# A change to a kernel

A Trainium2 kernel in raw Bass. Each change is traced through the code before it is run; then its result is given, and at the end why.

## The inputs

From the reference program:

~~~python
kernel_name = 'mk_conv_preact_d4_conv_nchw16_0a193b'
~~~

The reference program's inputs, by name, type and shape:

~~~text
x: float32 [8, 16, 128, 128]
L0_conv_w_attn: float32 [144, 48]
L0_conv_w_attn_proj: float32 [48, 48]
L0_conv_w_fc: float32 [192, 48]
L0_conv_w_fc_proj: float32 [48, 192]
L0_conv_conv_w: float32 [16, 48]
L0_conv_conv_b: float32 [16]
L1_conv_Wc: float32 [16, 16]
L1_conv_bc: float32 [16]
L1_conv_W1: float32 [16, 16]
L1_conv_b1: float32 [16]
L1_conv_W2: float32 [16, 16]
L1_conv_b2: float32 [16]
L1_conv_W3: float32 [16, 16]
L1_conv_b3: float32 [16]
L1_conv_W4: float32 [16, 16]
L1_conv_b4: float32 [16]
L2_conv_A: float32 [16, 16, 9, 6]
L2_conv_Bc: float32 [16, 16, 9, 4]
L3_conv_base_weight: float32 [16, 16, 9, 9]
L3_conv_spline_weight: float32 [16, 16, 9, 9, 8]
L3_conv_spline_scaler: float32 [16, 16, 9, 9]
L3_conv_bias_weight: float32 [16]
~~~

## The kernel

This version passes the check below. Parts that the changes do not touch are left out, as marked.

~~~python
import concourse.bass as bass
from concourse import mybir
from contextlib import ExitStack
F32 = mybir.dt.float32
BF16 = mybir.dt.bfloat16
I32 = mybir.dt.int32
ALU = mybir.AluOpType
ACT = mybir.ActivationFunctionType
AX = mybir.AxisListType
P = 128
NB, C, H, W = 8, 16, 128, 128
HW = H * W
GN_EPS = 1e-5
PW = W + 1
SUB = 509
# ... lines 16 to 18 left out
SUP = NSUB * SUB
NSUP = LINE // SUP
SLOTS = 3
# ... lines 22 to 24 left out
AROUND = [n for n in range(9) if n != CENTER]
X_PARTS = [0, 0, 0, 1, 1, 2]
A_PARTS = [0, 1, 2, 0, 1, 0]
DEG = 5
CG = 4
NCG = C // CG
KROWS = len(X_PARTS) * CG * DEG + 3
# ... lines 32 to 36 left out
        self.engine, self.sem, self.n = engine, sem, 0
# ... lines 38 to 41 left out
class Norm:
    CHUNKS = 32
    def __init__(self, nc, ctx, tag):
        def sb(name, shape):
            return ctx.enter_context(nc.sbuf_tensor(f"{tag}_{name}", shape, F32))
# ... lines 47 to 57 left out
        self.sums = ctx.enter_context(nc.psum_tensor(f"{tag}_sums", [P, 2], F32))
# ... lines 59 to 96 left out
EMB = 3 * C
SETS = 2
# ... lines 99 to 102 left out
TW = CW + 2
# ... lines 104 to 110 left out
T_WIDTHS = (3, 3, 2, 2)
# ... lines 112 to 114 left out
        self.first, self.attn, self.ahead, self.mlp, self.out = kind
# ... lines 116 to 119 left out
        self.last = pair * NCHUNK + t - 2
# ... lines 121 to 132 left out
        at, n = {"first": 0}, sizes[-1] if self.first else 0
# ... lines 134 to 150 left out
def norm0(nc, x, pair, g0):
    ROWS = 32
    with ExitStack() as ctx:
        def sb(name, shape, dt=F32):
            return ctx.enter_context(nc.sbuf_tensor(name, shape, dt))
        def sem(name):
            return ctx.enter_context(nc.semaphore(name))
        norm = Norm(nc, ctx, "n0")
        X = sb("n0_x", [P, HW])
        G = sb("n0_g", [P, H, W + 2])
# ... lines 161 to 189 left out
def layer0(nc, io, g0, x1):
    with ExitStack() as ctx:
        def sb(name, shape, dt=F32):
            return ctx.enter_context(nc.sbuf_tensor(name, shape, dt))
        def ps(name, shape):
            return ctx.enter_context(nc.psum_tensor(name, shape, F32))
        def sem(name):
            return ctx.enter_context(nc.semaphore(name))
# ... lines 198 to 206 left out
        TB = sb("a_tb", [P, F2, W + 2])
# ... lines 208 to 219 left out
        G = sb("a_g", [P, 2, 3, 512])
# ... lines 221 to 229 left out
        w_in, cent_made, w_ready = sem("a_w_in"), sem("a_cent_made"), sem("a_w_ready")
# ... lines 231 to 243 left out
        with nc.Block() as block:
# ... lines 245 to 248 left out
            def _(sp):
# ... lines 250 to 252 left out
                at = 0
# ... lines 254 to 256 left out
                for pair in range(NPAIR):
                    if pair:
                        sp.wait_ge(n1, pair * NCHUNK * 5)
                    for s in range(SETS):
                        rows = g0[(pair * SETS + s) * C:(pair * SETS + s + 1) * C]
                        for i in range(3):
                            to = TB[:, s * EMB + i * C:s * EMB + (i + 1) * C, :]
                            lo, hi = max(0, 1 - i), min(H, H + 1 - i)
# ... lines 265 to 281 left out
            def _(pe):
# ... lines 283 to 286 left out
                for m in range(3):
                    last = t_.matmul(cps[:, 1, m * F2:(m + 1) * F2], raw[:, F2 + m * P:F2 + (m + 1) * P], center,
# ... lines 289 to 291 left out
                def transposes(src, first, n, base, k):
                    pe.wait_ge(t_read, base + k + 1)
                    for j in range(n):
                        last = t_.transpose(tps[0:F2, k % 2, j * P:(j + 1) * P], src[:, first + j, :], ident[:])
# ... lines 296 to 298 left out
                def body(p):
# ... lines 300 to 316 left out
                    if p.out:
# ... lines 318 to 322 left out
                        for g in range(2):
# ... lines 324 to 326 left out
                            for j in range(4):
                                last = t_.matmul(cps[:, c % 2, j * 32:(j + 1) * 32], zT[:, g * 4 + j, :], wconv[:],
                                                 start=True, stop=True)
                            last.then_inc(c_made, 1)
                    if p.mlp:
                        for g in range(6):
# ... lines 333 to 337 left out
                            for j in range(4):
                                for m, lo, hi in ((1, 0, F2), (0, 0, EMB), (2, EMB, F2)):
                                    last = t_.matmul(cps[:, c % 2, j * F2 + lo:j * F2 + hi], G[:, g % 2, m, j * P:(j + 1) * P],
                                                     wfp[:, m, lo:hi], start=m == 1, stop=m == 2, skip_group_check=True)
                            last.then_inc(c_made, 1)
                    if p.attn:
# ... lines 344 to 349 left out
                        for g in range(6):
# ... lines 351 to 353 left out
                            for j in range(4):
                                last = t_.matmul(cps[:, c % 2, j * F2:(j + 1) * F2], yT[:, g // 2, (g % 2) * 4 + j, :], wproj[:],
# ... lines 356 to 375 left out
            def query_key(engine, d):
                lo, m = max(0, -d), TW - abs(d)
# ... lines 378 to 380 left out
            def _(dve):
# ... lines 382 to 427 left out
                def norm_out(p):
# ... lines 429 to 432 left out
                    dve.wait_ge(n3_r, p.last + 1)
# ... lines 434 to 437 left out
                def scores(p):
# ... lines 439 to 442 left out
                    for n, d in enumerate((-1, 0, 1, -2, 2)):
# ... lines 444 to 449 left out
                        lo, m = max(0, -d), TW - abs(d)
# ... lines 451 to 470 left out
                def values(p, d):
                    k = p.chunk
                    for e in range(3):
# ... lines 474 to 476 left out
                        v.tensor_tensor(out, val, a, ALU.mult).then_inc(val_v, 1)
# ... lines 478 to 495 left out
                def body(p):
# ... lines 497 to 526 left out
                    if p.first:
                        dve.wait_ge(xb_in, p.pair * (SETS * 16) + SETS * 16)
                        v.tensor_tensor(XB[:], XB[:], cbias[:].unsqueeze(2).broadcast_to([P, SETS * C, W]), ALU.add).then_inc(xb_ready, 1)
# ... lines 530 to 536 left out
            def _(pool):
                g_ = nc.gpsimd
                def body(p):
# ... lines 540 to 544 left out
                    for d in (-2, 2):
                        query_key(g_, d).then_inc(sc_p, 1)
                    for d in range(3):
                        y = PR[:, 3 * d, :]
                        for e in (1, 2):
# ... lines 550 to 552 left out
                            g_.tensor_tensor(y, y, PR[:, 3 * d + e, :], ALU.add).then_inc(val_p, 1)
                steps(pool, body)
            @block.scalar
            def _(act):
                s_ = nc.scalar
# ... lines 558 to 561 left out
                def inverse_std(var, r, sem_):
                    s_.activation(r, var, ACT.Abs_reciprocal_sqrt, bias=eps[:], scale=1.0 / EMB).then_inc(sem_, 1)
                def read_t(p, name, g, out, n):
                    k = p.t_at[name] + g
                    act.wait_ge(t_made, p.t_base + k + 1)
                    s_.activation(out, tps[0:F2, k % 2, 0:n * P].rearrange("f (w h) -> f w h", h=P), ACT.Copy).then_inc(t_read, 1)
                def gelu(p, g):
                    kb = p.behind
                    act.wait_ge(c_made, p.c_base + (p.c_at["mlp"] + g - 1 if g >= 2 else 0))
                    for m in range(3):
                        n = g * 3 + m
                        act.wait_ge(f_made, kb * 18 + n + 1)
                        s_.activation(G[:, g % 2, m, :], fps[:, n % 2, :], ACT.Gelu).then_inc(f_read, 1)
                def square_tokens(k, parity):
                    act.wait_ge(n1, k * 5 + 3)
                    s_.activation(hA[:], Tc[:, parity], ACT.Square).then_inc(n1_sq, 1)
# ... lines 578 to 580 left out
                def read_qkv(k, ws):
                    for w in ws:
                        act.wait_ge(q_made, k * TW + w + 1)
                        s_.activation(QKV[:, w, :], qps[:, w % 2, 0:3 * F2], ACT.Copy).then_inc(q_read, 1)
                def read_tokens(p, name, g):
                    at, n = sum(T_WIDTHS[:g]), T_WIDTHS[g]
                    read_t(p, name, g, hAT[:, at:at + n, :], n)
                def square_residual(p, d):
                    act.wait_ge(c_read, p.c_base + p.c_at["proj"] + 2 * d + 2 + 2)
                    s_.activation(hB[:, d], x1c[:, d], ACT.Square).then_inc(n2_sq, 1)
                def square_out(p, d):
                    act.wait_ge(c_read, p.c_base + p.c_at["mlp"] + 6 + 2)
                    s_.activation(squares()[:, d * CW:(d + 1) * CW, :], x2c[:, d], ACT.Square).then_inc(n3_sq, 1)
                def body(p):
# ... lines 595 to 608 left out
                    if p.out:
                        act.wait_ge(n3, p.last * 4 + 1)
# ... lines 611 to 623 left out
                    if p.attn:
                        act.wait_ge(soft, k * 9 + 6)
                        s_.activation(At[:], At[:], ACT.Exp, scale=float(HEAD) ** -0.5).then_inc(soft_exp, 1)
# ... lines 627 to 649 left out
def layer1(nc, x1, x2, pw, pair, w1):
    TILE = 1024
    NT = HW // TILE
    LOADS = 8
    with ExitStack() as ctx:
        def sb(name, shape, dt=F32):
            return ctx.enter_context(nc.sbuf_tensor(name, shape, dt))
        def sem(name):
            return ctx.enter_context(nc.semaphore(name))
        X = sb("l1_x", [P, HW])
        with ExitStack() as ctx1:
            def sb1(name, shape, dt=F32):
                return ctx1.enter_context(nc.sbuf_tensor(name, shape, dt))
            norm = Norm(nc, ctx1, "n1")
            G = sb1("l1_g", [P, HW])
# ... lines 665 to 673 left out
            fps = ctx1.enter_context(nc.psum_tensor("l1_fps", [P, 2, 132], F32))
            gps = ctx1.enter_context(nc.psum_tensor("l1_gps", [P, 2, 2, 512], F32))
            ops = ctx1.enter_context(nc.psum_tensor("l1_ops", [P, 2, 512], F32))
            x_in = [sem(f"l1_x_in{k}") for k in range(LOADS)]
            w_in = sem("l1_w_in")
# ... lines 679 to 692 left out
            with nc.Block() as block:
                @block.sync
                def _(sp):
# ... lines 696 to 699 left out
                    sp.dma_start(mats[:], w1[0]).then_inc(w_in, 16)
                    sp.dma_start(vecs[:], w1[1]).then_inc(w_in, 16)
# ... lines 702 to 707 left out
                def _(dve):
# ... lines 709 to 720 left out
                    dve.wait_ge(w_in, 32)
                    for m in range(2):
                        last = v.tensor_scalar(scaled[:, m, :], mats[:, 2 + m, :], stat[:, 4 + m:5 + m], None, ALU.mult)
                    last.then_inc(scaled_ready, 1)
# ... lines 725 to 727 left out
                    v.tensor_scalar(G[:], X[:], norm.rstd[:], norm.shift[:], ALU.mult, ALU.add).then_inc(g_ready, 1)
                    with dve.Fori(0, NT // 2) as it:
                        for j in range(2):
                            at = it * (2 * TILE) + j * TILE
# ... lines 732 to 735 left out
                            v.tensor_tensor(mix[:, j, :], gate[:, j, 0, :], G[:, bass.ds(at, TILE)],
                                            ALU.mult).then_inc(mix_ready, 1)
# ... lines 738 to 742 left out
                def _(pe):
# ... lines 744 to 746 left out
                    for m in range(2):
                        t.matmul(fps[:, m, 0:P], mats[:, m, :], scaled[:, m, :], start=True, stop=True)
                        last = t.matmul(fps[:, m, P:P + 1], scaled[:, m, :], vecs[:, m:m + 1], start=True, stop=True)
                    last.then_inc(fold_made, 1)
                    pe.wait_ge(g_ready, 1)
                    with pe.Fori(0, NT // 2) as it:
                        for j in range(2):
                            at = it * (2 * TILE) + j * TILE
                            for m in range(2):
                                pe.wait_ge(tanh_done, it * 4 + j * 2 + m + 2)
                                for q in range(2):
                                    last = t.matmul(gps[:, m, q, :], fold[:, m, :], G[:, bass.ds(at + q * 512, 512)],
                                                    start=True, stop=True)
                                last.then_inc(pre_made, 1)
                            pe.wait_ge(mix_ready, it * 2 + j + 1 + 2)
                            for q in range(2):
                                last = t.matmul(ops[:, q, :], mats[:, 4, :], mix[:, j, q * 512:(q + 1) * 512],
                                                start=True, stop=True)
                            last.then_inc(out_made, 1)
# ... lines 766 to 781 left out
def powers(nc, ctx, X, pw, pair):
    CH = SUB
    NCH = IMG // CH
    BUF = 3
    STORES = 3 * DEG
    with ExitStack() as ctx2:
        def sb(name, shape, dt=F32):
            return ctx2.enter_context(nc.sbuf_tensor(name, shape, dt))
        def sem(name):
            return ctx2.enter_context(nc.semaphore(name))
# ... lines 792 to 796 left out
        lo = sb("pw_lo", [P, BUF, DEG, CH], BF16)
        rest = sb("pw_rest", [P, DEG, CH])
        chain = sem("pw_chain")
        zeroed = sem("pw_zeroed")
# ... lines 801 to 807 left out
        with nc.Block() as block:
# ... lines 809 to 824 left out
            def _(pool):
                nc.gpsimd.memset(GP[:], 0.0).then_inc(zeroed, 1)
            @block.vector
            def _(dve):
# ... lines 829 to 831 left out
                dve.wait_ge(zeroed, 1)
                v.tensor_scalar(image_rows(GP), X[:].rearrange("p (h w) -> p h w", w=W), norm.rstd[:], norm.shift[:],
                                ALU.mult, ALU.add).then_inc(padded, 1)
                dve.wait_ge(padded, 1)
                with dve.Fori(0, NCH // BUF) as it:
                  for u in range(BUF):
# ... lines 838 to 840 left out
                    for i, (a, b) in enumerate(((0, 0), (1, 0), (1, 1), (3, 0))):
                        v.tensor_tensor(up[:, i, :], of[a], of[b], ALU.mult).then_inc(up_ready, 1)
# ... lines 843 to 847 left out
                    for i in range(DEG):
                        dve.wait_ge(mid_ready, k * DEG + i + 1)
                        v.tensor_tensor(lo[:, u, i, :], rest[:, i, :], mid[:, u, i, :], ALU.subtract).then_inc(lo_ready, 1)
# ... lines 851 to 855 left out
            def _(act):
# ... lines 857 to 859 left out
                with act.Fori(0, NCH // BUF) as it:
                  for u in range(BUF):
                    k = it * BUF + u
                    act.wait_ge(stored[u], it * (STORES * 16) + 16)
                    for i in range(DEG):
# ... lines 865 to 867 left out
                        s.activation(hi[:, u, i, :], src, ACT.Copy).then_inc(hi_ready, 1)
                    for i in range(DEG):
                        act.wait_ge(rest_ready, k * DEG + i + 1)
                        s.activation(mid[:, u, i, :], rest[:, i, :], ACT.Copy).then_inc(mid_ready, 1)
NPP = len(AROUND) // 2
NPAIRED = NCG * NPP
# ... lines 874 to 877 left out
Q_BANKS, P_BANKS, A_RING, R_RING = 2, 3, 18, 9
# ... lines 879 to 893 left out
def layer2(nc, pw, l2w, out2):
# ... lines 895 to 898 left out
    with ExitStack() as ctx:
        def sb(name, shape, dt=F32):
            return ctx.enter_context(nc.sbuf_tensor(name, shape, dt))
        def sem(name):
            return ctx.enter_context(nc.semaphore(name))
        wst = sb("l2_wst", [KROWS, 2, wcols], BF16)
        with ExitStack() as ctx0:
            raw = ctx0.enter_context(nc.sbuf_tensor("l2_raw", [KROWS, 2, wcols], F32))
            part = ctx0.enter_context(nc.sbuf_tensor("l2_part", [KROWS, wcols], BF16))
            total = ctx0.enter_context(nc.sbuf_tensor("l2_total", [KROWS, wcols], F32))
            mask = ctx0.enter_context(nc.sbuf_tensor("l2_mask", [KROWS, 3], F32))
            w_in = sem("l2_w_in")
            wchain = sem("l2_wchain")
            with nc.Block() as block:
                @block.sync
                def _(sp):
                    for k in range(2):
                        sp.dma_start(raw[:, k, :], l2w[k]).then_inc(w_in, 16)
                    sp.dma_start(mask[:], l2w[2]).then_inc(w_in, 16)
                @block.vector
                def _(dve):
                    v = nc.vector
                    link = Chain(dve, wchain)
                    dve.wait_ge(w_in, 48)
                    for k in range(2):
                        link(v.tensor_copy(part[:], raw[:, k, :]))
                        link(v.tensor_scalar(total[:], part[:], mask[:, 0:1], None, ALU.mult))
                        for m in (1, 2):
                            link(v.tensor_tensor(raw[:, k, :], raw[:, k, :], part[:], ALU.subtract))
                            link(v.tensor_copy(part[:], raw[:, k, :]))
                            link(v.scalar_tensor_tensor(total[:], part[:], mask[:, m:m + 1], total[:], ALU.mult, ALU.add))
                        link(v.tensor_copy(wst[:, k, :], total[:]))
        sums = sb("l2_sums", [P, 2, 32])
        pick = sb("l2_pick", [P, len(AROUND), 32])
# ... lines 933 to 935 left out
        S = sb("l2_s", [P, SLOTS, SUP])
        O = sb("l2_o", [P, 2, SUB])
        qps = ctx.enter_context(nc.psum_tensor("l2_qps", [P, Q_BANKS, 512], F32))
        pps = ctx.enter_context(nc.psum_tensor("l2_pps", [P, P_BANKS, 512], F32))
        sps = ctx.enter_context(nc.psum_tensor("l2_sps", [P, 512], F32))
        ops = ctx.enter_context(nc.psum_tensor("l2_ops", [P, 2, 512], F32))
# ... lines 942 to 952 left out
        o_made = sem("l2_o_made")
# ... lines 954 to 965 left out
        with nc.Block() as block:
            @block.sync
            def _(sp):
                sp.dma_start(sums[:], l2w[3]).then_inc(c_in, 16)
                sp.dma_start(pick[:], l2w[4]).then_inc(c_in, 16)
# ... lines 971 to 973 left out
                def load(g, u, made):
                    sp.wait_ge(p_made, made)
                    rows = 0
                    for x_part, times in ((0, 3), (1, 2), (2, 1)):
                        for r in range(times):
                            for cg in range(NCG):
                                src = pw[x_part, cg * CG:(cg + 1) * CG, :, bass.ds(g * SUP, SUP)].rearrange("c i n -> (c i) n")
                                sp.dma_start(mv[rows:rows + CG * DEG, u, cg, :], src).then_inc(mv_in[u], 16)
                            rows += CG * DEG
                def load_supertile(g, u):
                    load(g, u % SLOTS, (g + 1) * (NBLK * NSUB))
                def store(n, bank):
                    sp.wait_ge(o_copied, n + 1 + 1)
                    for j in range(NSUB):
                        sp.dma_start(out2[:, bass.ds(n * SUP + j * SUB, SUB)], O[32 * j:32 * j + C, bank, :]).then_inc(stored[bank], 16)
# ... lines 989 to 1003 left out
            def _(pool):
                g = nc.gpsimd
                g.memset(mv[:], 1.0).then_inc(cleared, 1)
                g.memset(S[:], 0.0).then_inc(cleared, 1)
                g.memset(O[:], 0.0).then_inc(cleared, 1)
                pool.wait_ge(cleared, 3)
                def step(it, s):
                    m = s - LAG_SQ
                    if m >= 0 and m % 2 == 0 and m % NBLK in sq_pool:
                        a = A[:, m % A_RING:m % A_RING + 2, :]
                        pool.wait_ge(root_done, it * STEPS + m + 2)
                        g.tensor_tensor(a, a, a, ALU.mult).then_inc(sq_p, 2)
                run_steps(pool, step)
            @block.tensor
            def _(pe):
                t = nc.tensor
                def product(k, s, out):
                    sub, n = divmod(s, NBLK)
# ... lines 1022 to 1025 left out
                    for cg in (2 * (n - NPAIRED), 2 * (n - NPAIRED) + 1):
                        at = NPAIRED * P + cg * P
                        last = t.matmul(out, wst[:, k, at:at + P], x[:, cg, cols],
                                        start=cg % 2 == 0, stop=cg % 2 == 1)
                    return last
                def shifted_sum(k, bank, slot):
                    for j in range(NSUB):
                        a = 0
                        while a < SUB:
# ... lines 1035 to 1037 left out
                            last = t.matmul(ops[32 * j:32 * j + 32, bank, a:a + n], pick[:, k, :],
                                            S[:, (slot + where) % SLOTS, src:src + n],
                                            start=False, stop=k == len(AROUND) - 1, skip_group_check=True)
                            a += n
                    if k == len(AROUND) - 1:
                        last.then_inc(o_made, 1)
# ... lines 1044 to 1047 left out
                for j in range(NSUB):
                    t.matmul(ops[32 * j:32 * j + 32, 1, 0:SUB], sums[:, 0, :], S[:, 2, 0:SUB], start=True, stop=False,
                             skip_group_check=True)
                def step(it, s):
                    sub, n = divmod(s, NBLK)
# ... lines 1053 to 1059 left out
                    if m >= 0:
                        pe.wait_ge(mul_done, it * STEPS + m - P_BANKS + 1 + A_RING)
                        product(0, m, pps[:, m % P_BANKS, 0:SUB]).then_inc(p_made, 1)
# ... lines 1063 to 1065 left out
                    sub, n = divmod(m, NBLK)
                    u, j = divmod(sub, NSUB)
                    if n < NPAIRED and n % NPP == NPP - 1:
# ... lines 1069 to 1071 left out
                        for pp in range(NPP):
                            last = t.matmul(sps[32 * pp:32 * pp + 32, 0:SUB], sums[:, 0, :],
                                            R[:, (m - NPP + 1 + pp) % R_RING, :], start=n == NPP - 1,
                                            stop=n == NPAIRED - 1, skip_group_check=True)
                        last.then_inc(summed, NPP)
                    if n >= NPAIRED:
# ... lines 1078 to 1080 left out
                        t.matmul(ops[32 * j:32 * j + 32, u % 2, 0:SUB], sums[:, 1, :], R[:, m % R_RING, :],
                                 start=n == NPAIRED, stop=False, skip_group_check=True).then_inc(summed, 1)
                    k, odd = divmod(m % (NBLK * NSUB) - SHIFT_FROM, SHIFT_EVERY)
# ... lines 1084 to 1092 left out
            def _(dve):
                v = nc.vector
                dve.sem_inc(mul_done, A_RING)
                def step(it, s):
# ... lines 1097 to 1102 left out
                    if m >= 0 and m % 2 == 0 and m % NBLK in SQ_DVE:
                        a = A[:, m % A_RING:m % A_RING + 2, :]
                        dve.wait_ge(root_done, it * STEPS + m + 2)
                        v.tensor_tensor(a, a, a, ALU.mult).then_inc(sq_v, 2)
                    m = s - LAG_MUL
                    if m >= 0:
# ... lines 1109 to 1111 left out
                        v.tensor_tensor(R[:, m % R_RING, :], pps[:, m % P_BANKS, 0:SUB], A[:, m % A_RING, :],
                                        ALU.mult).then_inc(mul_done, 1)
                run_steps(dve, step)
            @block.scalar
            def _(act):
                s_ = nc.scalar
                act.sem_inc(s_copied, 1)
                act.sem_inc(o_copied, 1)
                def copy_out(bank, n, done):
                    act.wait_ge(o_made, n + 1)
                    act.wait_ge(stored[bank], done + 16)
                    s_.activation(O[:, bank, :], ops[:, bank, 0:SUB], ACT.Copy).then_inc(o_copied, 1)
                act.wait_ge(cleared, 3)
                def step(it, s):
                    if s % NBLK in abs_act:
                        act.wait_ge(q_made, it * STEPS + s + 1)
                        act.wait_ge(mul_done, it * STEPS + s + 1)
                        s_.activation(A[:, s % A_RING, :], qps[:, s % Q_BANKS, 0:SUB], ACT.Abs).then_inc(abs_a, 1)
                    m = s - LAG_ROOT
                    if m >= 0 and m % 2 == 0:
# ... lines 1132 to 1134 left out
                        s_.activation(a, a, ACT.Abs_reciprocal_sqrt, bias=1.0).then_inc(root_done, 2)
                    m = s - LAG_COPY
                    if m < 0:
                        return
                    sub, n = divmod(m, NBLK)
                    u, j = divmod(sub, NSUB)
                    if n == NPAIRED - 1:
                        act.wait_ge(summed, it * STEPS + m + 1 + R_RING)
                        s_.activation(S[:, u % SLOTS, j * SUB:(j + 1) * SUB], sps[:, 0:SUB], ACT.Copy).then_inc(s_copied, 1)
                    if m % (NBLK * NSUB) == COPY_OUT:
                        copy_out((u + 1) % 2, it * BODY + u, (it * (BODY // 2) + u // 2) * (NSUB * 16))
                run_steps(act, step)
                copy_out(1, NSUP, NSUP // 2 * NSUB * 16)
SPLINE = 8
GRID_STEP = 2.0 / 5
QW = W + 2
CROWS = 4
CHN = CROWS * QW
NCK = (H + 2 + CROWS - 1) // CROWS
# ... lines 1154 to 1160 stand in the diff
        def sb(name, shape, dt=F32):
            return ctx.enter_context(nc.sbuf_tensor(name, shape, dt))
# ... lines 1163 to 1173 stand in the diff
            PIECES = 8
            ROWS = H // PIECES
            norm = Norm(nc, ctx1, "n3")
            Y = sb1("l3_y", [P, 3, ROWS * PW])
            G = sb1("l3_g", [P, NCK * CROWS, QW])
            sw = sb1("l3_sw", [P, 9, 9, C])
            scaler = sb1("l3_scaler", [P, 9, 9, C])
            bw = sb1("l3_bw", [P, 9, 9, C])
            x_in = [sem(f"l3_x_in{k}") for k in range(PIECES)]
            w_in = sem("l3_w_in")
            added, chain = sem("l3_added"), sem("l3_chain")
            zeroed, g_ready, g_stored = sem("l3_zeroed"), sem("l3_g_ready"), sem("l3_g_stored")
            with nc.Block() as block:
                @block.sync
                def _(sp):
                    for k in range(PIECES):
                        n = HW // PIECES
                        sp.dma_start(X[:, k * n:(k + 1) * n], x2[:, k * n:(k + 1) * n]).then_inc(x_in[k], 16)
                        if k >= 3:
                            sp.wait_ge(added, k - 2)
                        at = SUP + PW + k * ROWS * PW
                        rows = out2[:, SUP:].rearrange("c (b n) -> b c n", b=NB)[:, :, at - SUP:at - SUP + ROWS * PW]
                        sp.dma_start(Y[:, k % 3, :], rows).then_inc(x_in[k], 16)
# ... lines 1197 to 1203 stand in the diff
                        lo = k * ROWS // CROWS
                        hi = lo + ROWS // CROWS if k < PIECES - 1 else NCK
                        for j in range(QUAD):
                            to = g3[lo:hi, :, :, j, :].rearrange("k e c n -> (e c) k n")
                            src = G[32 * j:32 * j + 32, lo * CROWS:hi * CROWS, :].rearrange("p (k r) w -> p k (r w)", r=CROWS)
                            sp.dma_start(to, src).then_inc(g_stored, 16)
                    sp.wait_ge(g_stored, PIECES * QUAD * 16)
                @block.gpsimd
# ... lines 1212 to 1217 stand in the diff
                    g.memset(G[:, 1:H + 1, W + 1:], 0.0).then_inc(zeroed, 1)
                @block.vector
                def _(dve):
                    v = nc.vector
                    link = Chain(dve, chain)
                    def piece_in(e, k):
                        p, part = divmod(k, norm.CHUNKS // PIECES)
                        if part:
                            return
                        e.wait_ge(x_in[p], 32)
                        n = HW // PIECES
                        xk = X[:, p * n:(p + 1) * n].rearrange("p (h w) -> p h w", w=W)
                        yk = Y[:, p % 3, :].rearrange("p (h w) -> p h w", w=PW)[:, :, 1:1 + W]
# ... lines 1231 to 1248 stand in the diff
                                        norm.rstd[:], norm.shift[:], ALU.mult, ALU.add).then_inc(g_ready, 1)
                @block.tensor
                def _(pe):
                    norm.tensor_part(pe)
                @block.scalar
# ... lines 1254 to 1272 stand in the diff
        with nc.Block() as block:
            @block.sync
            def _(sp):
                def store(k):
                    sp.wait_ge(o_done, k + 1)
                    sp.dma_start(outv[:, k * 512:(k + 1) * 512], X[:, k * 512:(k + 1) * 512]).then_inc(stored, 16)
# ... lines 1279 to 1291 stand in the diff
                    store(k)
                sp.wait_ge(stored, NOUT * 16)
            @block.scalar
            def _(act):
                s_ = nc.scalar
                def distance(n):
                    x = gx[:, n % GX, :]
# ... lines 1299 to 1308 stand in the diff
                    if n + 1 < NUNIT:
                        distance(n + 1)
                    if n >= 2:
                        act.wait_ge(bases, n - 1)
# ... lines 1313 to 1321 stand in the diff
                def slopes(n):
                    x = gx[:, n % GX, :]
                    dve.wait_ge(v_done, n + 1)
                    if n >= 2:
                        dve.wait_ge(a3_done, n - 1)
                    v.tensor_scalar(na[:, n % 2, :], x, 2.0, 0.0, ALU.subtract, ALU.min).then_inc(na_done, 1)
                    dve.wait_ge(na_done, n + 1)
                    v.tensor_scalar(x, x, 1.0, 0.0, ALU.subtract, ALU.min).then_inc(nb_done, 1)
                def finish(k):
                    x = X[:, k * 512:(k + 1) * 512]
                    dve.wait_ge(o_made, k + 1)
                    v.scalar_tensor_tensor(x, ops[:, k % 2, :], cbias[:], x, ALU.add, ALU.add).then_inc(o_done, 1)
                slopes(0)
                for n in range(NUNIT):
                    k, e = divmod(n, PARITY)
                    if n + 1 < NUNIT:
                        slopes(n + 1)
                    dve.wait_ge(a2_done, n + 1)
# ... lines 1340 to 1349 stand in the diff
                g_ = nc.gpsimd
                for n in range(NUNIT):
                    k, e = divmod(n, PARITY)
# ... lines 1353 to 1398 stand in the diff
        return nc.dram_tensor(name, shape, dt, kind="Internal").ap()
    x1 = dram("x1", (P, HW))
    x2 = dram("x2", (P, HW))
    pw = dram("pw", (3, C, DEG, LINE), BF16)
    out2 = dram("out2", (C, SUP + LINE))
    g3 = dram("g3", (NCK, PARITY, C, QUAD, CHN))
    x = io["x"].rearrange("b c h w -> (b c) (h w)")
    if 0 in stages:
        g0 = dram("g0", (P, H, W + 2))
        norm0(nc, x, io["pair"], g0)
        layer0(nc, io, g0, x1)
    if 1 in stages:
        layer1(nc, x1 if 0 in stages else x, x2, pw, io["pair"], (io["w1_mats"], io["w1_vecs"]))
    if 2 in stages:
# ... lines 1413 to 1419 stand in the diff
    def diagonal(m, times):
        rows, cols = m.shape
        full = np.zeros((times * rows, times * cols), m.dtype)
        for k in range(times):
            full[k * rows:(k + 1) * rows, k * cols:(k + 1) * cols] = m
        return full
    a = {k: np.ascontiguousarray(v) for k, v in inputs.items()}
    f32 = np.float32
    got = {"x": a["x"]}
    got["pair"] = diagonal(np.full((2, 2), 0.5, f32), P // 2)
    wa = a["L0_conv_w_attn"]
    order = np.array([c * 3 + i for i in range(3) for c in range(C)])
    qkv = np.zeros((2, 48, 3, 2, 48), f32)
    for s in range(2):
        for k in range(3):
            qkv[s, :, k, s, :] = wa[k * 48:(k + 1) * 48][:, order].T
    got["w0_qkv"] = qkv.reshape(96, 288)
    got["w0_proj"] = diagonal(a["L0_conv_w_attn_proj"][order], 2)
    fc = np.zeros((2, 48, 2, 192), f32)
    for s in range(2):
        fc[s, :, s, :] = a["L0_conv_w_fc"][:, order].T
    got["w0_fc"] = fc.reshape(96, 384)
    got["w0_fc_proj"] = diagonal(a["L0_conv_w_fc_proj"][order], 2)
    got["w0_conv"] = diagonal(a["L0_conv_conv_w"][:, order].T, 2)
    got["w0_bias"] = np.ascontiguousarray(np.broadcast_to(np.tile(a["L0_conv_conv_b"], 2), (P, 2 * C)))
    got["ident"] = np.eye(P, dtype=f32)
    got["w0_center"] = diagonal((np.eye(48) - 1.0 / 48).astype(f32), 2)
    got["w1_mats"] = np.ascontiguousarray(np.stack(
        [diagonal(a["L1_conv_" + n], NB) for n in ("Wc", "W1")]
        + [diagonal(a["L1_conv_" + n].T, NB) for n in ("W2", "W3", "W4")], axis=1))
    got["w1_vecs"] = np.ascontiguousarray(np.stack([np.tile(a["L1_conv_" + n], NB) for n in ("bc", "b1", "b2", "b3", "b4")], axis=1))
    for name, src in (("w2_p", a["L2_conv_A"]), ("w2_q", a["L2_conv_Bc"])):
        full = np.zeros((C, C, 9, DEG + 1), f32)
# ... lines 1453 to 1455 left out
        paired = np.zeros((KROWS, NCG, NPP, CG, 2, C), f32)
        centre = np.zeros((KROWS, NCG, 8, C), f32)
        for cg in range(NCG):
            for c in range(CG):
                w = full[:, cg * CG + c]
                for j in range(len(X_PARTS)):
                    rows = slice(j * CG * DEG + c * DEG, j * CG * DEG + (c + 1) * DEG)
                    for k, p in enumerate(AROUND):
                        paired[rows, cg, k // 2, c, k % 2, :] = w[:, p, 1:].T
                    centre[rows, cg, (cg % 2) * CG + c, :] = w[:, CENTER, 1:].T
                for k, p in enumerate(AROUND):
                    paired[-3:, cg, k // 2, c, k % 2, :] = w[:, p, 0]
                centre[-3:, cg, (cg % 2) * CG + c, :] = w[:, CENTER, 0]
        got[name] = np.ascontiguousarray(np.concatenate([paired.reshape(KROWS, -1), centre.reshape(KROWS, -1)], axis=1))
    mask = np.zeros((KROWS, 3), f32)
    for j, part in enumerate(A_PARTS):
        mask[j * CG * DEG:(j + 1) * CG * DEG, part] = 1
    mask[-3:] = np.eye(3)
    got["w2_mask"] = mask
    sums = np.zeros((P, 2, 32), f32)
    sums[np.arange(P), 0, np.arange(P) % 32] = 1
    sums[np.arange(P), 1, np.arange(P) % C] = 1
    got["w2_sums"] = sums
    pick = np.zeros((P, len(AROUND), 32), f32)
    pick[np.arange(P), np.arange(P) // C, np.arange(P) % C] = 1
    got["w2_pick"] = pick
    sw = a["L3_conv_spline_weight"].transpose(4, 1, 2, 3, 0)
    got["w3_spline"] = np.ascontiguousarray(sw.reshape(P, 9, 9, C))
    sc = a["L3_conv_spline_scaler"].transpose(1, 2, 3, 0)
# ... lines 1485 to 1491 stand in the diff
def kernel(**inputs):
    import numpy as np
    import concourse.bacc as bacc
    from concourse.bass_utils import run_bass_kernel_spmd
    nc = bacc.Bacc("TRN2", target_bir_lowering=False, num_devices=1)
    arrays = lay_out(inputs)
    io = {k: nc.dram_tensor(f"in_{k}", v.shape, mybir.dt.from_np(v.dtype), kind="ExternalInput").ap() for k, v in arrays.items()}
    io["out"] = nc.dram_tensor("out_x", (NB, C, H, W), F32, kind="ExternalOutput").ap()
    build(nc, io)
    r = run_bass_kernel_spmd(nc, [{f"in_{k}": v for k, v in arrays.items()}], core_ids=[0])
    return r.results[0]["out_x"]
~~~

## The check

Each version is built for the chip and then run in the instruction-level simulator with its race detector on. The run must end, and the outputs must be finite and agree with the reference within bounds. A version can fail by a data race, a semaphore race, a deadlock, NaN or inf, wrong values, a read of memory that it has not written, or a refusal by the build. The simulator fills memory that was never written with NaN and refuses most reads of bytes that still belong to an earlier tile.

## Change 1, to the kernel above

~~~diff
--- before.py
+++ after.py
@@ -1154,7 +1154,8 @@
 NOUT = H // CROWS
 PARITY, QUAD = 2, NB // 2
 UNIT = QUAD * CHN
-GX, BSLOTS = 3, 3
+GX, BSLOTS, PSLOTS, PBANKS = 3, 2, 3, 6
+HALF = 2
 assert QUAD * 32 == P and NCK == NOUT + 1
 def layer3(nc, x2, out2, pair, l3w, g3, out):
     with ExitStack() as ctx:
@@ -1163,11 +1164,12 @@
         def sem(name):
             return ctx.enter_context(nc.semaphore(name))
         X = sb("l3_x", [P, HW])
-        wsp = sb("l3_wsp", [P, PARITY, 9, 32])
-        wba = sb("l3_wba", [P, 9, NB, C])
+        wsp = sb("l3_wsp", [P, 3, 64])
+        wba = sb("l3_wba", [P, 2, 3, QUAD, C])
+        pick = sb("l3_pick", [P, 3, 32])
         place = sb("l3_place", [P, 1])
         cbias = sb("l3_cbias", [P, 1])
-        mask = sb("l3_mask", [P, NB])
+        mask = sb("l3_mask", [P, QUAD])
         with ExitStack() as ctx1:
             def sb1(name, shape, dt=F32):
                 return ctx1.enter_context(nc.sbuf_tensor(name, shape, dt))
@@ -1197,7 +1199,7 @@
                         if k == 1:
                             norm.sync_part(sp, pair)
                             for t, src in ((sw, l3w[0]), (scaler, l3w[1]), (bw, l3w[2]), (place, l3w[3]), (cbias, l3w[4]),
-                                           (mask, l3w[5])):
+                                           (mask, l3w[5]), (pick, l3w[6])):
                                 sp.dma_start(t[:], src).then_inc(w_in, 16)
                     for k in range(PIECES):
                         sp.wait_ge(g_ready, k + 1)
@@ -1212,6 +1214,7 @@
                 def _(pool):
                     g = nc.gpsimd
                     g.memset(wsp[:], 0.0).then_inc(zeroed, 1)
+                    g.memset(wba[:], 0.0).then_inc(zeroed, 1)
                     g.memset(G[:, 0, :], 0.0).then_inc(zeroed, 1)
                     g.memset(G[:, H + 1:, :], 0.0).then_inc(zeroed, 1)
                     g.memset(G[:, 1:H + 1, 0:1], 0.0).then_inc(zeroed, 1)
@@ -1231,18 +1234,20 @@
                         v.tensor_tensor(xk, xk, yk, ALU.add).then_inc(added, 1)
                         e.wait_ge(added, p + 1)
                         if p == 3:
-                            e.wait_ge(w_in, 6 * 16)
-                            e.wait_ge(zeroed, 1)
+                            e.wait_ge(w_in, 7 * 16)
+                            e.wait_ge(zeroed, 2)
                             link(v.tensor_tensor(sw[:], sw[:], scaler[:], ALU.mult))
                             link(v.tensor_reduce(scaler[:, 0, :, :], sw[:].rearrange("p m n f -> p n f m"), AX.X, ALU.add))
-                            for e_ in range(PARITY):
-                                v.tensor_scalar(wsp[:, e_, :, C * e_:C * e_ + C], scaler[:, 0, :, :], 1.0 / 6, None, ALU.mult)
+                            for dy in range(3):
+                                v.tensor_scalar(wsp[:, :, C * dy:C * dy + C], scaler[:, 0, 3 * dy:3 * dy + 3, :], 1.0 / 6, None, ALU.mult)
                             link(v.tensor_reduce(sw[:, 0, :, :], bw[:].rearrange("p m n f -> p n f m"), AX.X, ALU.add))
-                            for b in range(NB):
-                                last = v.tensor_scalar(wba[:, :, b, :], sw[:, 0, :, :], mask[:, b:b + 1], None, ALU.mult)
+                            for lo, both, dy in ((0, 0, 0), (64, 0, 1), (0, 1, 2)):
+                                for b in range(QUAD):
+                                    last = v.tensor_scalar(wba[lo:lo + 64, both, :, b, :], sw[lo:lo + 64, 0, 3 * dy:3 * dy + 3, :],
+                                                           mask[lo:lo + 64, b:b + 1], None, ALU.mult)
                             link(last)
                     norm.vector_part(dve, link, lambda k, n: X[:, k * n:(k + 1) * n], piece_in)
-                    dve.wait_ge(zeroed, 5)
+                    dve.wait_ge(zeroed, 6)
                     x3 = X[:].rearrange("p (h w) -> p h w", w=W)
                     for k in range(PIECES):
                         v.tensor_scalar(G[:, 1 + k * ROWS:1 + (k + 1) * ROWS, 1:1 + W], x3[:, k * ROWS:(k + 1) * ROWS, :],
@@ -1254,19 +1259,22 @@
                 def _(act):
                     norm.scalar_part(act)
         gx = sb("l3_gx", [P, GX, UNIT])
-        gs = sb("l3_gs", [P, 2, CHN])
-        S = sb("l3_s", [P, BSLOTS, CHN])
+        gs = sb("l3_gs", [P, HALF, CHN])
+        S = sb("l3_s", [P, PSLOTS, HALF, CHN])
         na = sb("l3_na", [P, 2, UNIT])
         a2 = sb("l3_a2", [P, 2, UNIT])
-        b2 = sb("l3_b2", [P, 2, UNIT])
+        b2 = sb("l3_b2", [P, UNIT])
         B = sb("l3_bases", [P, PARITY, QUAD, BSLOTS * CHN])
+        planes = sb("l3_planes", [P, QUAD, PSLOTS * CROWS, W])
+        pps = ctx.enter_context(nc.psum_tensor("l3_pps", [P, PBANKS, 512], F32))
         ops = ctx.enter_context(nc.psum_tensor("l3_ops", [P, 2, 512], F32))
         gx_in = [sem(f"l3_gx_in{k}") for k in range(GX)]
-        gs_in = [sem(f"l3_gs_in{k}") for k in range(2)]
+        gs_in = sem("l3_gs_in")
         v_done, silu_done = sem("l3_v_done"), sem("l3_silu_done")
         na_done, nb_done = sem("l3_na_done"), sem("l3_nb_done")
         a2_done, b2_done = sem("l3_a2_done"), sem("l3_b2_done")
         a3_done, b3_done, bases = sem("l3_a3_done"), sem("l3_b3_done"), sem("l3_bases_ready")
+        plane_made, plane_kept = sem("l3_plane_made"), sem("l3_plane_kept")
         o_made, o_done, stored = sem("l3_o_made"), sem("l3_o_done"), sem("l3_o_stored")
         NUNIT = NCK * PARITY
         outv = out.rearrange("b c h w -> (b c) (h w)")
@@ -1279,13 +1287,19 @@
                 for n in range(NUNIT):
                     k, e = divmod(n, PARITY)
                     if n >= GX:
-                        sp.wait_ge(b3_done, n - GX + 1)
+                        sp.wait_ge(bases, n - GX + 1)
                     src = g3[k, e].rearrange("c j n -> c (j n)").unsqueeze(0).broadcast_to([SPLINE, C, UNIT])
                     sp.dma_start(gx[:, n % GX, :], src).then_inc(gx_in[n % GX], 16)
                     if e == 0:
-                        if k >= 2:
-                            sp.wait_ge(silu_done, k - 1)
-                        sp.dma_start(gs[:, k % 2, :], g3[k].rearrange("e c j n -> j (e c) n")).then_inc(gs_in[k % 2], 16)
+                        if k:
+                            sp.wait_ge(silu_done, k)
+                        for h in range(HALF):
+                            rows = g3[k].rearrange("e c j n -> j (e c) n")[2 * h:2 * h + 2]
+                            sp.dma_start(gs[0:64, h, :], rows).then_inc(gs_in, 16)
+                            sp.dma_start(gs[64:P, h, 0:CHN - QW], rows[:, :, QW:]).then_inc(gs_in, 16)
+                            if k + 1 < NCK:
+                                below = g3[k + 1].rearrange("e c j n -> j (e c) n")[2 * h:2 * h + 2, :, 0:QW]
+                                sp.dma_start(gs[64:P, h, CHN - QW:], below).then_inc(gs_in, 16)
                     elif k >= 4:
                         store(k - 4)
                 for k in range(NCK - 4, NOUT):
@@ -1299,10 +1313,18 @@
                     act.wait_ge(gx_in[n % GX], (n // GX + 1) * 16)
                     s_.activation(x, x, ACT.Abs, bias=place[:], scale=1.0 / GRID_STEP).then_inc(v_done, 1)
                 def silu(k):
-                    act.wait_ge(gs_in[k % 2], (k // 2 + 1) * 16)
-                    if k >= BSLOTS:
-                        act.wait_ge(o_made, k - BSLOTS + 1)
-                    s_.activation(S[:, k % BSLOTS, :], gs[:, k % 2, :], ACT.Silu).then_inc(silu_done, 1)
+                    pieces = (k + 1) * 6 if k + 1 < NCK else k * 6 + 4
+                    act.wait_ge(gs_in, pieces * 16)
+                    if k >= PSLOTS:
+                        act.wait_ge(o_made, k - PSLOTS + 1)
+                    s_.activation(S[:, k % PSLOTS, :, :], gs[:], ACT.Silu).then_inc(silu_done, 1)
+                def keep(k, j):
+                    act.wait_ge(plane_made, k * QUAD + j + 1)
+                    if k >= PSLOTS:
+                        act.wait_ge(o_made, k - PSLOTS + 1)
+                    at = k % PSLOTS * CROWS
+                    s_.activation(planes[:, j, at:at + CROWS, :], pps[:, (k * QUAD + j) % PBANKS, :].rearrange("p (r w) -> p r w", w=W),
+                                  ACT.Copy).then_inc(plane_kept, 1)
                 distance(0)
                 for n in range(NUNIT):
                     k, e = divmod(n, PARITY)
@@ -1313,9 +1335,17 @@
                     act.wait_ge(na_done, n + 1)
                     s_.activation(a2[:, n % 2, :], na[:, n % 2, :], ACT.Square).then_inc(a2_done, 1)
                     act.wait_ge(nb_done, n + 1)
-                    s_.activation(b2[:, n % 2, :], gx[:, n % GX, :], ACT.Square, scale=2.0).then_inc(b2_done, 1)
-                    if e == 0:
+                    if n:
+                        act.wait_ge(b3_done, n)
+                    s_.activation(b2[:], gx[:, n % GX, :], ACT.Square, scale=2.0).then_inc(b2_done, 1)
+                    if n >= 3:
+                        for j in (0, 1) if e else (2, 3):
+                            keep((n - 3) // PARITY, j)
+                    if e == 1:
                         silu(k)
+                for n in range(NUNIT, NUNIT + 3):
+                    for j in (0, 1) if n % PARITY else (2, 3):
+                        keep((n - 3) // PARITY, j)
             @block.vector
             def _(dve):
                 v = nc.vector
@@ -1340,10 +1370,10 @@
                     v.tensor_tensor(a2[:, n % 2, :], a2[:, n % 2, :], na[:, n % 2, :], ALU.mult).then_inc(a3_done, 1)
                     dve.wait_ge(b2_done, n + 1)
                     dve.wait_ge(nb_done, n + 1)
-                    v.tensor_tensor(b2[:, n % 2, :], b2[:, n % 2, :], gx[:, n % GX, :], ALU.mult).then_inc(b3_done, 1)
-                    if e == 0 and k >= BSLOTS:
-                        finish(k - BSLOTS)
-                for k in range(NCK - BSLOTS, NOUT):
+                    v.tensor_tensor(gx[:, n % GX, :], b2[:], gx[:, n % GX, :], ALU.mult).then_inc(b3_done, 1)
+                    if e == 1 and k >= 3:
+                        finish(k - 3)
+                for k in range(NCK - 3, NOUT):
                     finish(k)
             @block.gpsimd
             def _(pool):
@@ -1353,46 +1383,66 @@
                     pool.wait_ge(a3_done, n + 1)
                     pool.wait_ge(b3_done, n + 1)
                     if e == 0 and k >= BSLOTS:
-                        pool.wait_ge(o_made, k - BSLOTS + 1)
+                        pool.wait_ge(plane_made, (k - BSLOTS + 1) * QUAD)
                     at = k % BSLOTS * CHN
-                    g_.tensor_tensor(B[:, e, :, at:at + CHN], b2[:, n % 2, :].rearrange("p (j n) -> p j n", j=QUAD),
+                    g_.tensor_tensor(B[:, e, :, at:at + CHN], gx[:, n % GX, :].rearrange("p (j n) -> p j n", j=QUAD),
                                      a2[:, n % 2, :].rearrange("p (j n) -> p j n", j=QUAD), ALU.subtract).then_inc(bases, 1)
             @block.tensor
             def _(pe):
                 t = nc.tensor
                 def pieces(k, dy):
-                    row = k % BSLOTS * CROWS + dy
-                    ring = BSLOTS * CROWS
+                    row = k % PSLOTS * CROWS + dy
+                    ring = PSLOTS * CROWS
                     if row >= ring:
                         return [(0, CROWS, row - ring)]
                     if row + CROWS <= ring:
                         return [(0, CROWS, row)]
                     return [(0, ring - row, row), (ring - row, row + CROWS - ring, 0)]
-                for k in range(NOUT):
+                def multiply(k):
+                    pe.wait_ge(bases, PARITY * (k + 1))
+                    at = k % BSLOTS * CHN
+                    for j in range(QUAD):
+                        m = k * QUAD + j
+                        if m >= PBANKS:
+                            pe.wait_ge(plane_kept, m - PBANKS + 1)
+                        for dx in range(3):
+                            for e in range(PARITY):
+                                x = B[:, e, j, at:at + CHN].rearrange("p (r w) -> p r w", w=QW)[:, :, dx:dx + W]
+                                last = t.matmul(pps[64 * e:64 * e + 64, m % PBANKS, :].rearrange("p (r w) -> p r w", w=W), wsp[:, dx, :],
+                                                x, start=dx == 0, stop=dx == 2, skip_group_check=True)
+                        last.then_inc(plane_made, 1)
+                def gather(k):
                     bank = ops[:, k % 2, :]
                     rows_out = bank.rearrange("p (r w) -> p r w", w=W)
                     if k >= 2:
                         pe.wait_ge(o_done, k - 1)
                     pe.wait_ge(silu_done, k + 2)
-                    silu = S[:].rearrange("p k (r w) -> p (k r) w", w=QW)
-                    first = True
+                    silu = S[:].rearrange("p k h (r w) -> p k h r w", w=QW)
+                    for both, dy in ((0, 0), (1, 2)):
+                        for to, n, row in pieces(k, dy):
+                            slots = [(to, n, row)]
+                            if row % CROWS + n > CROWS:
+                                cut = CROWS - row % CROWS
+                                slots = [(to, cut, row), (to + cut, n - cut, row + cut)]
+                            for to_, n_, row_ in slots:
+                                slot, r = divmod(row_, CROWS)
+                                for dx in range(3):
+                                    for h in range(HALF):
+                                        t.matmul(rows_out[64 * h:64 * h + 64, to_:to_ + n_, :],
+                                                 wba[:, both, dx, :, :].rearrange("p b f -> p (b f)"),
+                                                 silu[:, slot, h, r:r + n_, dx:dx + W], start=both == 0 and dx == 0, stop=False,
+                                                 skip_group_check=True)
+                    pe.wait_ge(plane_kept, (k + 2) * QUAD)
                     for dy in range(3):
                         for to, n, row in pieces(k, dy):
-                            for dx in range(3):
-                                t.matmul(rows_out[:, to:to + n, :], wba[:, 3 * dy + dx, :, :].rearrange("p b f -> p (b f)"),
-                                         silu[:, row:row + n, dx:dx + W], start=first, stop=False, skip_group_check=True)
-                                first = False
-                    for e in range(PARITY):
-                        pe.wait_ge(bases, PARITY * (k + 1) + e + 1)
-                        base = B[:, e].rearrange("p j (r w) -> p j r w", w=QW)
-                        for dy in range(3):
-                            for to, n, row in pieces(k, dy):
-                                for dx in range(3):
-                                    for j in range(QUAD):
-                                        last = t.matmul(rows_out[32 * j:32 * j + 32, to:to + n, :], wsp[:, e, 3 * dy + dx, :],
-                                                        base[:, j, row:row + n, dx:dx + W], start=False,
-                                                        stop=e == 1 and dy == 2 and dx == 2, skip_group_check=True)
+                            for j in range(QUAD):
+                                last = t.matmul(rows_out[32 * j:32 * j + 32, to:to + n, :], pick[:, dy, :],
+                                                planes[:, j, row:row + n, :], start=False, stop=dy == 2, skip_group_check=True)
                     last.then_inc(o_made, 1)
+                multiply(0)
+                for k in range(NOUT):
+                    multiply(k + 1)
+                    gather(k)
 def build(nc, io, stages=(0, 1, 2, 3)):
     nc.disable_value_cache = True
     def dram(name, shape, dt=F32):
@@ -1413,7 +1463,7 @@
         layer2(nc, pw, (io["w2_p"], io["w2_q"], io["w2_mask"], io["w2_sums"], io["w2_pick"]), out2)
     if 3 in stages:
         layer3(nc, x2, out2, io["pair"],
-               (io["w3_spline"], io["w3_scaler"], io["w3_base"], io["w3_place"], io["w3_bias"], io["w3_mask"]),
+               (io["w3_spline"], io["w3_scaler"], io["w3_base"], io["w3_place"], io["w3_bias"], io["w3_mask"], io["w3_pick"]),
                g3, io["out"])
 def lay_out(inputs):
     import numpy as np
@@ -1485,7 +1535,12 @@
     got["w3_scaler"] = np.ascontiguousarray(np.broadcast_to(sc, (SPLINE,) + sc.shape).reshape(P, 9, 9, C))
     bw = a["L3_conv_base_weight"].transpose(1, 2, 3, 0)
     got["w3_base"] = np.ascontiguousarray(np.broadcast_to(bw, (NB,) + bw.shape).reshape(P, 9, 9, C))
-    got["w3_mask"] = np.repeat(np.eye(NB, dtype=f32), C, axis=0)
+    got["w3_mask"] = np.tile(np.repeat(np.eye(QUAD, dtype=f32), C, axis=0), (2, 1))
+    planes = np.zeros((2, 4, C, 3, 2, C), f32)
+    for dy in range(3):
+        for e in range(2):
+            planes[e, dy, :, dy, e, :] = np.eye(C)
+    got["w3_pick"] = planes.reshape(P, 3, 32)
     got["w3_place"] = np.repeat(3.5 - np.arange(SPLINE), C).astype(f32).reshape(P, 1)
     got["w3_bias"] = np.tile(a["L3_conv_bias_weight"], NB).reshape(P, 1)
     return got
~~~

### Trace

1. The hunks, in order.
- Constants: `BSLOTS` 3 to 2; new `PSLOTS=3`, `PBANKS=6`, `HALF=2`.
- Weights: `wsp` [P,3,64], `wba` [P,2,3,4,16], new `pick` [P,3,32], `mask` [P,4].
- Loads: `pick` is a seventh transfer on `w_in`.
- Pool: a second memset (`wba`), so `zeroed` reaches 6.
- DVE: packing of `wsp` and `wba`; waits 112, 2 and 6.
- Buffers: `S` by halves, single `b2`, smaller `B`, new `planes`, PSUM `pps` (6 banks), one `gs_in`, new `plane_made`, `plane_kept`.
- Sync: gx waits on `bases`; gs arrives in 6 pieces.
- ACT: `silu`, `keep`, tail keeps. DVE: b3 into gx, `finish(k-3)`. Pool: B reuse by `plane_made`, reads gx. PE: `multiply`, `gather`.
- Host: `w3_pick`, new `w3_mask`.

2. Space, in bytes per partition of the second block: X 65536, `wsp` 768, `wba` 1536, `pick` 384, `place`+`cbias`+`mask` 24, gx 24960, gs 4160, S 12480, na 16640, a2 16640, b2 8320, B 33280, planes 24576. The total is 209304. The Trainium skill's SBUF page gives 224 KiB active less 16 KiB scratch, 212992. That leaves about 3,500 for rounding. The old sum was 207688. The `ctx1` tensors are not alive then. PSUM: 6 banks of `pps` plus 2 of `ops` is exactly 8; the `Norm` sums belong to `ctx1`. It fits, narrowly.

3. Weight preparation. Are seven loads counted? `sw, scaler, bw, place, cbias, mask, pick` give 7*16, matching `e.wait_ge(w_in, 7 * 16)`. The first two memsets are `wsp` and `wba`, so `zeroed` 2 covers them: each Q7 core takes Pool instructions in order, so the second cannot complete before the first. Six memsets match `wait_ge(zeroed, 6)`.
`wsp[:, :, C*dy:C*dy+C]` is [P,3,16], as is `scaler[:, 0, 3*dy:3*dy+3, :]`; columns 48..63 stay zero. The source is behind a `link`.
`wba`: (0,0,0), (64,0,1), (0,1,2) put dy 0 on the lower half and dy 1 on the upper half of `both`=0, and dy 2 on the lower half of `both`=1. The upper half of `both`=1 keeps zero. Output, source and mask scalar all start at the same partition `lo`. These two tensors are read only in the next block.

4. gs pieces. Does every byte of `gs` have a writer? For each h: [0:64] takes 520, [64:128] takes 0:390 from `rows[:, :, QW:]` and 390:520 from the next chunk. That is 6 transfers; at k=32 there are 4, matching `k * 6 + 4` = 196. At k=32 upper columns 390:520 hold chunk 31's old data, finite. They would be row 132. `gather(31)` touches slot 32 only for dy 2, rows 0 and 1, so they are never read by a matmul.
Is the one shared semaphore ambiguous? Chunk k's transfers are issued only after `sp.wait_ge(silu_done, k)`, and silu(k-1) has itself waited for the whole earlier count. Only one chunk's transfers are ever counted towards a wait, so this closes.

5. Layout of the silu half. G partition 32j+16e+c is image 2j+e. Half h holds j=2h,2h+1, so partitions 0..63 are images 4h..4h+3. `mask[p,b]` picks (p%64)//16==b. Output column 16b+f at 64h+ gives image 4h+b, which is the layout of `outv`. Upper partitions hold the image one row later, so the `both`=0 matmul at rows 4k..4k+3 sums dy 0 and dy 1 together.
Rows: k%3=2, dy 2 gives row 10 and pieces (0,2,10),(2,2,0). k%3=0 gives (0,4,2), cut into (0,2,2),(2,2,4). Correct slots.

6. PSUM bits. In `gather`, `start` holds for `both==0 and dx==0`; dy 0 is one piece of four rows, so each h starts once over the full 512 columns and its own two quadrants. The PSUM page says `first_mm` clears only the written quadrants, so h=1 does not clear h=0. The `pick` matmuls at 32j then accumulate on set bits. In `multiply`, e=0 and e=1 start separately on quadrants 0-1 and 2-3, again disjoint. All contractions are over 128 rows, so there are no different row tiles. N is at most 512.

7. Spline half. `pps[64e+16dy+f]` is the sum over dx of tap (dy,dx). `pick[64e+16dy+c, dy, 16e+c]=1` sends it to 32j+16e+c, image 2j+e. The (2,4,C,3,2,C) host array reshapes to [128,3,32] in that order. `planes[:, j, row:row+n, :]` is a 12-row ring with no internal cut. Rows 48..63 of each half come from zero weights, so are written as zero before being read.

8. Reuse of buffers.
- B: pool at e=0, k>=2 waits `plane_made` (k-1)*4, so multiply(k-2) has read the slot; e=1 follows in program order.
- pps: m>=6 waits `plane_kept` m-5, the copy of m-6. TensorE and ACT are never in one bank together.
- planes and S: k>=3 wait `o_made` k-2, gather(k-3) being the last reader of slot k-3.
- ops: gather(k) waits `o_done` k-1.
- b2: ACT waits `b3_done` n, the DVE read of unit n-1.
- gx: b3 now writes `gx[:, n % GX, :]`, read by Pool; sync waits `bases` n-2 before reloading, the read of unit n-3. The ACT reader is ordered before b3 by `b2_done`.
- a2: ACT waits `bases` n-1.

9. Counts of keeps. n=3 gives keep(0,0..1), n=4 keep(0,2..3), n=5 keep(1,0..1); n=65 gives keep(31,0..1), and the tail n=66,67,68 gives 31:(2,3), 32:(0,1), 32:(2,3). All 132 in order, as `plane_kept` assumes. finish: k=3..32 gives 0..29, tail 30,31. Stores: k=4..32 gives 0..28, tail 29..31.

10. Deadlock? PE order is multiply(0), multiply(1), gather(0), multiply(2), gather(1).
- ACT at n=2k+3 needs multiply(k), which sits behind gather(k-2). That needs keep(k-1,3) (ACT n=2k+2), silu(k-1) (n=2k-1) and finish(k-4) (DVE end of unit 2k-1). All are earlier on their engines. multiply(k) also needs `bases` 2k+2, whose a2 and b2 were issued at ACT n=2k+1.
- silu(k) at n=2k+1 needs gather(k-3), hence keep(k-2,3) at n=2k: earlier.
- DVE finish(k-3) after unit 2k+1 needs keep(k-2,3) at ACT n=2k: already passed, since b2 of unit 2k+1 came after it.
- Sync at 2k waits silu(k-1); ACT asks for gx 2k+1 at n=2k, after silu(k-1). Store(k-4) at 2k+1 needs finish(k-4), DVE unit 2k-1; ACT asks for gx 2k+2 at n=2k+1.
- DVE b3(n-1), awaited by ACT at n, comes after slopes(n), whose distance(n) ACT issued at n-1.
- Last: gather(31) needs keep(32,3) and silu 33, both issued without waiting on it.
No cycle.

11. Operands. `keep` reads PSUM fp32 on ACT and writes SBUF; Pool touches only gx, a2, B in SBUF. Column offsets 64h and 64e with M=64 match the array's 32-strip placement. DMA shapes [64,390] against [2,32,390] equal in count.

12. Weighing. No fault was found. The riskiest new access is the overwrite of a `planes` slot, closed by `act.wait_ge(o_made, k - PSLOTS + 1)`; a narrow margin is the about 3,500 bytes of SBUF. The forecast is that the version passes.

Verdict before the run: it passes the check (chance of passing: 88 in 100).

### Result

The version passed the check. It also gave the right result on a Trainium2 chip.

## Why change 1 passed

A near version deadlocked:

~~~text
DeadlockException: Deadlock detected!
simulate(): machine quiescent with 45 timeline(s) still parked — deadlock:
  core 0 I-40985: parked on SemWait { wait: SyncWait { sync_type: semaphore, id: 239, ant_name: Some("l3_silu_done"), wait_mode: sem_ge_imm, wait_value: Some(4), wait_reg: None }, receive_overhead_ns: 0 }
  core 0 I-41441: parked on SemWait { wait: SyncWait { sync_type: semaphore, id: 249, ant_name: Some("l3_o_made"), wait_mode: sem_ge_imm, wait_value: Some(1), wait_reg: None }, receive_overhead_ns: 8 }
[cut]
~~~

From that version to this one:

~~~diff
--- before.py
+++ after.py
@@ -1339,9 +1339,9 @@
                         act.wait_ge(b3_done, n)
                     s_.activation(b2[:], gx[:, n % GX, :], ACT.Square, scale=2.0).then_inc(b2_done, 1)
-                    if e == 0:
-                        silu(k)
                     if n >= 3:
                         for j in (0, 1) if e else (2, 3):
                             keep((n - 3) // PARITY, j)
+                    if e == 1:
+                        silu(k)
                 for n in range(NUNIT, NUNIT + 3):
                     for j in (0, 1) if n % PARITY else (2, 3):
@@ -1372,5 +1372,5 @@
                     dve.wait_ge(nb_done, n + 1)
                     v.tensor_tensor(gx[:, n % GX, :], b2[:], gx[:, n % GX, :], ALU.mult).then_inc(b3_done, 1)
-                    if e == 0 and k >= 3:
+                    if e == 1 and k >= 3:
                         finish(k - 3)
                 for k in range(NCK - 3, NOUT):
~~~

The tightest place is the order inside ACT's unit loop. `silu(k)` reuses a slot of `S`, so for k=3 it waits `o_made` 1, which is `gather(0)`. `gather(0)` waits `pe.wait_ge(plane_kept, (k + 2) * QUAD)`, that is 8, and the eighth copy is `keep(1, 3)`, issued by ACT at n=6.

In the near version `silu(3)` stood at n=6 ahead of those keeps. ACT waited for `gather(0)`, which waited for a copy queued behind ACT's own wait. The message fits: one timeline is parked on `l3_o_made` 1, likely ACT in `silu(3)`, though DVE's `finish(0)` waits for the same value. The one parked on `l3_silu_done` 4 is likely sync at k=4, since PE would still be in `gather(0)`. The list is cut.

The passing version issues the keeps first and holds `silu(k)` for `if e == 1:`, so `silu(3)` comes at n=7, after `keep(1, 3)`. By the printed waits, moving `silu` is enough: `finish(0)` at unit 6 would come after that unit's `b2` was made, and ACT could go on to the keeps. That half-move is not run.

The rule comes from the code: a wait must not stand, in one engine's stream, ahead of an instruction that its own release needs.

The trace in hindsight. Step 10 decided it: "silu(k) at n=2k+1 needs gather(k-3), hence keep(k-2,3) at n=2k: earlier". For k=3 that is n=7 against n=6, exactly the order the near version lacked. Step 12 named the `planes` overwrite and the about 3,500 bytes of SBUF as the risky points, not this order, but step 10 had closed it.

Step 11: "Pool touches only gx, a2, B in SBUF" is false for the whole function. Pool also clears `wsp`, `wba` and `G` in the first block; the words hold for the second block. The recounted figures hold: 209304 and 207688 bytes, 196 gs transfers, 132 keeps.

The result settles that the SBUF total fits. One step rested on left-out lines: step 3's "The source is behind a `link`" needs the body of `Chain`, which is not printed.

To carry over. When a change makes one in-order engine both copy out tiles and reuse a ring slot, check that the copies the slot's release depends on are issued before the wait for that slot, working out the unit number of each for the first reuse.
